# A change to a kernel

A Trainium2 kernel in Tile for eight cores. Each change is traced through the code before it is run; then its result is given, and at the end why.

## The inputs

From the reference program:

~~~python
kernel_name = 'mk_decoder_preln_d1_seqx_r2_f0b5b6'
~~~

The reference program's inputs, by name, type and shape, before any split over the cores:

~~~text
x: bfloat16 [2, 2048, 512]
ctx_1024: bfloat16 [2, 77, 512]
L0_attn_W_q: bfloat16 [512, 512]
L0_attn_W_k: bfloat16 [512, 512]
L0_attn_W_v: bfloat16 [512, 512]
L0_attn_W_o: bfloat16 [512, 512]
L0_ffn_weights: bfloat16 [512, 512]
L0_ffn_scale: bfloat16 [512]
L0_ffn_bias: bfloat16 [512]
~~~

## The kernel

This version passes the check below.

~~~python
import ml_dtypes
import numpy as np
import concourse.bass as bass
from concourse import mybir
B, S, D, H, DK, FC = 2, 2048, 512, 16, 32, 77
EPS = 1e-5
GELU_A = 0.044715
GELU_C = 1.5957691216057308
RC = 4.25
NPT = 18
NQ = 256
XCH = ((0, 0, 512), (1, 0, 512), (2, 0, 512), (3, 0, 256), (3, 256, 256))
OWNER = {0: (0, 0), 1: (0, 256), 2: (1, 0), 3: (1, 256), 4: (2, 0), 5: (2, 256), 6: (3, 0), 7: (4, 0)}
LAST = len(XCH) - 1
BLOCKS = [(0, (0, 1)), (1, (0, 1)), (0, (2,)), (1, (2,)), (0, (3,)), (1, (3,)), (2, (0, 1, 2, 3)), (3, (0, 1, 2, 3))]
BLOCKS += [(c, (4, 5)) for c in range(4)] + [(c, (6, 7)) for c in range(4)] + [(c, tuple(range(8))) for c in range(4, 8)]
def input_shard_spec():
    heads = (("core_b", "hbm"), None)
    return {
        "x": ("core_a", None, None),
        "ctx_1024": ("core_a", None, None),
        "L0_attn_W_q": heads,
        "L0_attn_W_k": heads,
        "L0_attn_W_v": heads,
    }
def _tables():
    inv = 1.0 / 10000.0 ** (np.arange(0, DK, 2, dtype=np.float32) / DK)
    ang = np.arange(S, dtype=np.float32)[None, :] * inv[:, None].astype(np.float32)
    cos = np.repeat(np.cos(ang), 2, axis=0)
    sin = np.repeat(np.sin(ang), 2, axis=0)
    sin[0::2] *= -1.0
    t = np.stack([np.tile(cos, (4, 1)), np.tile(sin, (4, 1))], axis=1)
    t = t.reshape(128, 2, 4, 512).transpose(2, 0, 1, 3)
    return np.ascontiguousarray(t).astype(np.float16)
class Clock:
    LAT = 0.2
    def __init__(self):
        self.t = {"pe": 0.0, "act": 0.0, "dve": 0.0, "pool": 0.0}
        self.mode = None
    def op(self, eng, cost, ready=0.0):
        start = max(self.t[eng], ready + self.LAT)
        self.t[eng] = start + cost
        return self.t[eng]
    def pe(self, cols, mode, ready=0.0):
        start = max(self.t["pe"] + (0.11 if mode != self.mode else 0.0), ready + self.LAT)
        self.mode = mode
        self.t["pe"] = start + cols / 1950.0
        return self.t["pe"]
def kernel(tc, ins, outs):
    nc = tc.nc
    bf, f32, f16, i32 = mybir.dt.bfloat16, mybir.dt.float32, mybir.dt.float16, mybir.dt.int32
    AF, ALU, ET = mybir.ActivationFunctionType, mybir.AluOpType, mybir.EngineType
    x, ctx = ins["x"], ins["ctx_1024"]
    out = outs[0]
    group = [list(range(8))]
    ck = Clock()
    rope_d = nc.inline_tensor(_tables(), name="rope_tables")
    cst = np.zeros((128, 256), np.float32)
    cst[:, :128] = np.eye(128)
    cst[np.arange(128), 128 + (np.arange(128) ^ 1)] = 1.0
    cst_d = nc.inline_tensor(cst.astype(ml_dtypes.bfloat16), name="const_mats")
    pid_pe = nc.tensor.partition_id()
    pid_sp = nc.sync.partition_id()
    slot0 = nc.tensor.snap((pid_pe // 4) * 4)
    tok0 = nc.sync.snap((pid_sp % 4) * 128)
    tok0s = nc.sync.snap((pid_sp % 4) * 64)
    with (
        tc.manual_schedule(engines={ET.PE, ET.Activation, ET.DVE, ET.Pool, ET.SP}),
        tc.sbuf_pool(name="const", bufs=1) as cp,
        tc.sbuf_pool(name="xin", bufs=2) as xp,
        tc.sbuf_pool(name="work", bufs=2) as wp,
        tc.sbuf_pool(name="once", bufs=1) as w1,
        tc.sbuf_pool(name="big", bufs=4) as bp,
        tc.sbuf_pool(name="od", bufs=4) as odp,
        tc.sbuf_pool(name="pt", bufs=NPT // 2) as pp,
        tc.psum_pool(name="ops", bufs=1) as ops,
        tc.psum_pool(name="mps", bufs=2) as mps,
    ):
        sps_pool = tc.psum_pool(name="sps", bufs=1)
        sps = sps_pool.__enter__()
        V_, A_, G_, T_ = nc.vector, nc.scalar, nc.gpsimd, nc.tensor
        xg = [bp.tile([128, 4, 512], bf, name="xg") for grp in range(4)]
        rope = [cp.tile([128, 2, 512], f16, name=f"rope{grp}") for grp in range(4)]
        cmat = cp.tile([128, 256], bf, name="cmat")
        ident, pswap = cmat[:, 0:128], cmat[:, 128:256]
        wraw = {nm: cp.tile([128, 512], bf, name=f"w{nm}") for nm in ("q", "k", "v")}
        A_.preload_act_table_set("natural_log_exp_and_others")
        def load_w(nm):
            nc.sync.dma_start(out=wraw[nm][:], in_=ins[f"L0_attn_W_{nm}"][:, :])
        for n in range(4):
            nc.sync.dma_start(out=xg[0][:, n, :], in_=x[0, n * 128 : (n + 1) * 128, :])
            if n == 0:
                nc.sync.dma_start(out=cmat[:], in_=cst_d[:, :])
        load_w("q")
        load_w("k")
        nc.sync.dma_start(out=rope[0][:], in_=rope_d[0])
        load_w("v")
        for grp in range(1, 4):
            nc.sync.dma_start(
                out=xg[grp][:],
                in_=x[0, grp * 512 : (grp + 1) * 512, :].rearrange("(n p) d -> p n d", p=128),
            )
            nc.sync.dma_start(out=rope[grp][:], in_=rope_d[grp])
        wo_raw = cp.tile([128, 4, 512], bf, name="wo_raw")
        nc.sync.dma_start(out=wo_raw[:], in_=ins["L0_attn_W_o"][:, :].rearrange("(n p) d -> p n d", p=128))
        wf_raw = cp.tile([128, 4, 512], bf, name="wf_raw")
        nc.sync.dma_start(out=wf_raw[:], in_=ins["L0_ffn_weights"][:, :].rearrange("(n p) d -> p n d", p=128))
        ctx_sb = cp.tile([FC, 512], bf, name="ctx_sb")
        nc.sync.dma_start(out=ctx_sb[:], in_=ctx[0, :, :])
        fscale = cp.tile([128, 4], bf, name="fscale")
        with nc.allow_non_contiguous_dma("small per-row scale"):
            nc.sync.dma_start(out=fscale[:], in_=ins["L0_ffn_scale"][:].rearrange("(n p) -> p n", p=128))
        biasb = cp.tile([128, 512], bf, name="biasb")
        nc.sync.dma_start(out=biasb[:], in_=ins["L0_ffn_bias"][:].unsqueeze(0).to_broadcast([128, 512]))
        xown = []
        for j, (grp, qo, nq) in enumerate(XCH):
            n = nq // 4
            t = cp.tile([n, 512], bf, name=f"xown{j}")
            off = tok0 if n == 128 else tok0s
            nc.sync.dma_start(out=t[:], in_=x[0, bass.ds(off + grp * 512 + qo, n), :])
            xown.append(t)
        dummy = cp.tile([128, 512], bf, name="dummy")
        V_.memset(dummy[:], 0.5)
        epsc = cp.tile([128, 1], f32, name="epsc")
        V_.memset(epsc[:], EPS)
        ones = cp.tile([128, 32], bf, name="ones")
        V_.memset(ones[:], 1.0)
        neghalf = cp.tile([128, 4], f32, name="neghalf")
        G_.memset(neghalf[:], -0.5)
        wtile = ops.tile([128, 2, NQ], f32, name="O")
        def warm(n):
            for _ in range(n):
                T_.matmul(wtile[:].rearrange("p a b -> p (a b)"), dummy[:, 0:128], dummy[:], start=True, stop=True)
        warm(8)
        xT = [cp.tile([128, 4, 512], bf, name=f"xT{grp}") for grp in range(4)]
        KT = [cp.tile([128, 512], bf, name=f"K{g}") for g in range(4)]
        QT = [cp.tile([128, 512], bf, name=f"Q{g}") for g in range(4)]
        V = [cp.tile([128, 4, 128], bf, name=f"V{grp}") for grp in range(4)]
        mv = [cp.tile([128, 4, 2], f32, name=f"mv{grp}") for grp in range(4)]
        nb = [cp.tile([128, 4], f32, name=f"nb{grp}") for grp in range(4)]
        rs = [cp.tile([128, 4], f32, name=f"rs{grp}") for grp in range(4)]
        def stats(grp, lo, hi):
            st = wp.tile([128, 2, 6], f32, name="st")
            for n in range(lo, hi):
                V_.bn_stats(st[:, n - lo, :], xg[grp][:, n, :])
            for n in range(lo, hi):
                V_.bn_aggr(mv[grp][:, n, :], st[:, n - lo, :])
        wT = {}
        def score_tile(three):
            return sps.tile([128, 3, 512], f32, name="s3") if three else sps.tile([128, 2, 512], f32, name="s2")
        def wtrans(nm):
            ps = score_tile(nm == "q")
            v = ps[:, 0:2, :].rearrange("p a b -> p (a b)").rearrange("p (d n) -> p d n", n=256)
            for dt in range(4):
                T_.matmul(v[:, dt, :], wraw[nm][:, dt * 128 : (dt + 1) * 128], cmat[:], start=True, stop=True)
            wT[nm] = cp.tile([128, 4, 256], bf, name=f"wT{nm}")
            return v, wT[nm]
        def ln_exp(grp, lo, hi):
            lv = wp.tile([128, 4], f32, name="lv")
            A_.activation(lv[:, lo:hi], mv[grp][:, lo:hi, 1], AF.Ln, bias=epsc[:, 0:1])
            A_.activation(rs[grp][:, lo:hi], lv[:, lo:hi], AF.Exp, scale=-0.5)
        xh = {}
        st23 = cp.tile([128, 2, 6], f32, name="st23")
        def normalise_x(eng, grp, n):
            t = wp.tile([128, 512], bf, name=f"xh{n % 2}")
            if eng is V_:
                V_.tensor_scalar(t[:], xg[grp][:, n, :], mv[grp][:, n, 0:1], rs[grp][:, n : n + 1], ALU.subtract, ALU.mult)
            else:
                G_.tensor_scalar(t[:], xg[grp][:, n, :], rs[grp][:, n : n + 1], nb[grp][:, n : n + 1], ALU.mult, ALU.add)
            xh[grp, n] = t
        def neg_mean_rstd(grp, lo, hi):
            G_.tensor_tensor(out=nb[grp][:, lo:hi], in0=mv[grp][:, lo:hi, 0], in1=rs[grp][:, lo:hi], op=ALU.mult)
            G_.tensor_scalar(nb[grp][:, lo:hi], nb[grp][:, lo:hi], -1.0, 0.0, ALU.mult, ALU.add)
        def group_rstd(grp, lo, hi):
            ve = wp.tile([128, 4], f32, name="ve")
            G_.tensor_scalar(ve[:, lo:hi], mv[grp][:, lo:hi, 1], 1.0, EPS, ALU.mult, ALU.add)
            G_.tensor_tensor(out=rs[grp][:, lo:hi], in0=ve[:, lo:hi], in1=neghalf[:, lo:hi], op=ALU.pow)
            neg_mean_rstd(grp, lo, hi)
        def rope_add(grp, t, dst, sl):
            r = wp.tile([128, 2, 256], bf, name="tt")
            V_.tensor_tensor(out=r[:], in0=t, in1=rope[grp][:, :, sl], op=ALU.mult)
            V_.tensor_tensor(out=dst[:, sl], in0=r[:, 0, :], in1=r[:, 1, :], op=ALU.add)
        def project(nm, t, grp, sl):
            for half in range(2):
                for dt in range(4):
                    T_.matmul(t[:, half, :], wT[nm][:, dt, half * 128 : half * 128 + 128], xT[grp][:, dt, sl], start=dt == 0, stop=dt == 3)
        def bank(t, i):
            return t[:, i, :].rearrange("p (a b) -> p a b", a=2)
        ha, hb = slice(0, 256), slice(256, 512)
        stats(0, 0, 2)
        ln_exp(0, 0, 2)
        psq, tq = wtrans("q")
        V_.bn_stats(st23[:, 0, :], xg[0][:, 2, :])
        normalise_x(V_, 0, 0)
        normalise_x(V_, 0, 1)
        A_.activation(tq[:], psq, AF.Copy)
        x01 = mps.tile([128, 2, 4, 128], bf, name="m")
        for n in range(2):
            for dt in range(4):
                T_.transpose(x01[:, n, dt, :], xh[0, n][:, dt * 128 : (dt + 1) * 128], ident)
        psk, tk = wtrans("k")
        A_.activation(tk[:], psk, AF.Copy)
        warm(3)
        V_.bn_stats(st23[:, 1, :], xg[0][:, 3, :])
        for n in range(2):
            V_.bn_aggr(mv[0][:, 2 + n, :], st23[:, n, :])
        group_rstd(0, 2, 4)
        for n in range(2):
            V_.tensor_copy(xT[0][:, :, n * 128 : (n + 1) * 128], x01[:, n, :, :])
        t2 = score_tile(True)
        t3 = score_tile(False)
        project("q", bank(t2, 0), 0, ha)
        normalise_x(V_, 0, 2)
        normalise_x(V_, 0, 3)
        rope_add(0, bank(t2, 0), QT[0], ha)
        project("k", bank(t3, 0), 0, ha)
        x23 = mps.tile([128, 2, 4, 128], bf, name="m")
        for n in range(2):
            for dt in range(4):
                T_.transpose(x23[:, n, dt, :], xh[0, 2 + n][:, dt * 128 : (dt + 1) * 128], ident)
        A_.activation(xT[0][:, :, 256:512].rearrange("p d (n t) -> p n d t", n=2), x23[:], AF.Copy)
        rope_add(0, bank(t3, 0), KT[0], ha)
        stats(1, 0, 2)
        group_rstd(1, 0, 2)
        ck.t.update(pe=0.0, act=0.0, dve=1.5, pool=1.5)
        k_ready = [0.0] + [1e9] * 7
        q_ready = [0.0] + [1e9] * 7
        v_ready = [1e9] * 8
        s_ready = [0.0, 0.0, 2.5] + [1e9] * 5
        psum = {"free": 0.0, "last": 0.0}
        def released(e):
            psum["free"], psum["last"] = psum["last"], e
            return e
        def evac(cost, e):
            return released(ck.op("dve", cost, e))
        def rotary_q(grp):
            p1 = mps.tile([128, 512], f32, name="m")
            for dt in range(4):
                if dt == 2:
                    yield 0.0, 1024, "hold"
                T_.matmul(p1[:], wT["q"][:, dt, 0:128], xT[grp][:, dt, :], start=dt == 0, stop=dt == 3)
                e = ck.pe(512, "f")
            ps = wp.tile([128, 512], bf, name="p1s")
            V_.tensor_copy(ps[:], p1[:])
            e = evac(0.65, e)
            t1 = wp.tile([128, 512], bf, name="t1")
            V_.tensor_tensor(out=t1[:], in0=ps[:], in1=rope[grp][:, 0, :], op=ALU.mult)
            ck.op("dve", 0.4)
            yield e, 512
            p2 = mps.tile([128, 512], f32, name="m")
            T_.matmul(p2[:], pswap, ps[:], start=True, stop=True)
            e = ck.pe(512, "f", e)
            t2 = wp.tile([128, 512], bf, name="t2")
            V_.tensor_tensor(out=t2[:], in0=p2[:], in1=rope[grp][:, 1, :], op=ALU.mult)
            e = evac(0.65, e)
            V_.tensor_tensor(out=QT[grp][:], in0=t1[:], in1=t2[:], op=ALU.add)
            e = ck.op("dve", 0.45)
            q_ready[2 * grp] = q_ready[2 * grp + 1] = e
        def v_half(hg):
            grp, o = hg // 2, 2 * (hg % 2)
            yield 0.0, 512
            ps = mps.tile([128, 2, 128], f32, name="m")
            for n in range(2):
                if n:
                    yield 0.0, 512, "hold"
                for dt in range(4):
                    T_.matmul(ps[:, n, :], xT[grp][:, dt, (o + n) * 128 : (o + n + 1) * 128], wT["v"][:, dt, :], start=dt == 0, stop=dt == 3)
                e = ck.pe(512, "f")
            V_.tensor_copy(V[grp][:, o : o + 2, :], ps[:])
            v_ready[hg] = evac(0.4, e)
        def rstd_of(hg):
            grp, o = hg // 2, 2 * (hg % 2)
            stats(grp, o, o + 2)
            group_rstd(grp, o, o + 2)
            s_ready[hg] = ck.op("pool", 1.3, ck.op("dve", 1.4))
        def normalised(hg, eng):
            grp, o = hg // 2, 2 * (hg % 2)
            for n in range(o, o + 2):
                normalise_x(eng, grp, n)
                e = ck.op("dve", 0.35, s_ready[hg]) if eng is V_ else ck.op("pool", 0.75, s_ready[hg])
            return e
        def turned(hg, e):
            grp, o = hg // 2, 2 * (hg % 2)
            yield e, 512
            ps = mps.tile([128, 4, 256], bf, name="m")
            for n in range(2):
                if n:
                    yield e, 512, "hold"
                for dt in range(4):
                    T_.transpose(ps[:, dt, n * 128 : (n + 1) * 128], xh[grp, o + n][:, dt * 128 : (dt + 1) * 128], ident)
                e2 = ck.pe(512, "f", e)
            V_.tensor_copy(xT[grp][:, :, o * 128 : o * 128 + 256], ps[:])
            x_ready[hg] = evac(0.65, e2)
        def rotated(nm, hg, pool):
            grp, o = hg // 2, 2 * (hg % 2)
            sl = slice(o * 128, o * 128 + 256)
            dst = KT[grp] if nm == "k" else QT[grp]
            if pool is mps:
                yield x_ready[hg], 1024
            else:
                yield x_ready[hg], 1024, "hold"
            pk = pool.tile([128, 2, 256], f32, name="m" if pool is mps else "O")
            for half in range(2):
                if half:
                    yield 0.0, 1024, "hold"
                for dt in range(4):
                    T_.matmul(pk[:, half, :], wT[nm][:, dt, half * 128 : half * 128 + 128], xT[grp][:, dt, sl], start=dt == 0, stop=dt == 3)
                e = ck.pe(1024, "f", x_ready[hg])
            rope_add(grp, pk[:], dst, sl)
            e = ck.op("dve", 0.65, e)
            if pool is mps:
                released(e)
            (k_ready if nm == "k" else q_ready)[hg] = ck.op("dve", 0.3)
        def keys(hg):
            yield from rotated("k", hg, mps)
        x_ready = [0.0] * 8
        def first_task():
            yield 0.3, 1024
            pk = mps.tile([128, 2, 256], f32, name="m")
            project("k", pk, 0, hb)
            e = ck.pe(2048, "f")
            rope_add(0, pk[:], KT[0], hb)
            evac(0.65, e)
            k_ready[1] = ck.op("dve", 0.3, e)
            e2 = normalised(2, G_)
            yield 0.3, 1024, "hold"
            pq = ops.tile([128, 2, NQ], f32, name="O")
            project("q", pq, 0, hb)
            e = ck.pe(2048, "f")
            rope_add(0, pq[:], QT[0], hb)
            q_ready[1] = ck.op("dve", 0.95, e)
            rstd_of(3)
            yield from turned(2, e2)
            n3 = normalised(3, G_)
            yield from rotated("k", 2, ops)
            yield from turned(3, n3)
            yield from rotated("k", 3, ops)
            rstd_of(4)
            yield from rotated("q", 2, mps)
            n4 = normalised(4, G_)
            yield from rotated("q", 3, ops)
            yield 0.0, 512
            ps = mps.tile([128, 4, 128], bf, name="m")
            for dt in range(4):
                T_.transpose(ps[:, dt, :], wraw["v"][:, dt * 128 : (dt + 1) * 128], ident)
            wT["v"] = cp.tile([128, 4, 128], bf, name="wTv")
            V_.tensor_copy(wT["v"][:], ps[:])
            e = evac(0.4, ck.pe(512, "f"))
            rstd_of(5)
            yield e, 0
            yield from v_half(0)
            yield from v_half(1)
            yield from turned(4, n4)
            n5 = normalised(5, G_)
            yield from v_half(2)
            yield from keys(4)
            rstd_of(6)
            yield from v_half(3)
            yield from turned(5, n5)
            n6 = normalised(6, G_)
            yield from v_half(4)
            yield from keys(5)
            rstd_of(7)
            yield from turned(6, n6)
            n7 = normalised(7, G_)
            yield from v_half(5)
            yield from keys(6)
            yield from turned(7, n7)
            yield from v_half(6)
            yield from keys(7)
            yield from v_half(7)
        def q_task(grp):
            yield 0.0, 1024
            yield from rotary_q(grp)
        late = {}
        def evac_t(dst, src, cols):
            V_.tensor_copy(dst, src)
            return evac(0.065 + cols * 0.52 / 1000, ck.t["pe"])
        def wo_task():
            woT = bp.tile([128, 4, 512], bf, name="xg")
            for g in range(4):
                yield 0.0, 512
                ps = mps.tile([128, 4, 128], bf, name="m")
                for m in range(4):
                    T_.transpose(ps[:, m, :], wo_raw[:, m, g * 128 : (g + 1) * 128], ident)
                ck.pe(512, "f")
                evac_t(woT[:, g, :], ps[:].rearrange("p a b -> p (a b)"), 512)
            late["woT"] = woT
        def wf_task():
            sg = bp.tile([128, 4, 512], bf, name="xg")
            sm = cp.tile([128, 4], f32, name="sgm")
            sst = cp.tile([128, 4, 6], f32, name="sst")
            smv = cp.tile([128, 4, 2], f32, name="smv")
            fs = cp.tile([128, 4], f32, name="fs32")
            V_.tensor_copy(fs[:], fscale[:])
            for n in range(4):
                G_.tensor_scalar(sg[:, n, :], wf_raw[:, n, :], 0.0, 2.0, ALU.is_ge, ALU.mult)
                e = ck.op("pool", 2.1)
            yield e, 0
            for n in range(4):
                V_.bn_stats(sst[:, n, :], sg[:, n, :])
                ck.op("dve", 0.65)
                yield ck.t["pe"] + 0.6, 0
            for n in range(4):
                V_.bn_aggr(smv[:, n, :], sst[:, n, :])
            V_.tensor_copy(sm[:], smv[:, :, 0])
            for n in range(4):
                V_.tensor_scalar(sg[:, n, :], sg[:, n, :], sm[:, n : n + 1], fs[:, n : n + 1], ALU.subtract, ALU.mult)
                e = ck.op("dve", 0.33)
                if n % 2:
                    yield ck.t["pe"] + 0.6, 0
            wfT = bp.tile([128, 4, 512], bf, name="xg")
            for dt in range(4):
                yield e, 512
                ps = mps.tile([128, 4, 128], bf, name="m")
                for n in range(4):
                    T_.transpose(ps[:, n, :], sg[:, n, dt * 128 : (dt + 1) * 128], ident)
                ck.pe(512, "f")
                evac_t(wfT[:, dt, :], ps[:].rearrange("p a b -> p (a b)"), 512)
            late["wfT"] = wfT
        def ctx_task():
            cm = cp.tile([FC, 1], f32, name="cm")
            cc = w1.tile([FC, 512], bf, name="cc")
            V_.tensor_reduce(out=cm[:], in_=ctx_sb[:], axis=mybir.AxisListType.X, op=ALU.add)
            V_.tensor_scalar(cm[:], cm[:], 1.0 / 512.0, None, ALU.mult)
            V_.tensor_scalar(cc[:], ctx_sb[:], cm[:, 0:1], None, ALU.subtract)
            yield ck.op("dve", 1.2), 512
            cT = cp.tile([128, 4, FC], bf, name="cT")
            ps = mps.tile([128, 4, 128], bf, name="m")
            for dt in range(4):
                T_.transpose(ps[:, dt, 0:FC], cc[:, dt * 128 : (dt + 1) * 128], ident[0:FC, 0:FC])
            ck.pe(512, "f")
            evac_t(cT[:], ps[:, :, 0:FC], 4 * FC)
            late["cT"] = cT
        fin = {}
        def tmp(shape, dt, final, name):
            return (fin["pool"] if final else mps).tile(shape, dt, name=name if final else "m")
        def row_rstd(src, n):
            st = wp.tile([128, 6], f32, name="lst")
            V_.bn_stats(st[:n], src)
            m = wp.tile([128, 2], f32, name="lmv")
            V_.bn_aggr(m[:n], st[:n])
            e = ck.op("dve", 0.75)
            r = wp.tile([128, 1], f32, name="lrs")
            ve = wp.tile([128, 1], f32, name="lve")
            G_.tensor_scalar(ve[:n], m[:n, 1:2], 1.0, EPS, ALU.mult, ALU.add)
            G_.tensor_tensor(out=r[:n], in0=ve[:n], in1=neghalf[:n, 0:1], op=ALU.pow)
            return r, ck.op("pool", 0.9, e)
        def transposed(src, n, final):
            ps = tmp([128, 4, 128], bf, final, "fxt")
            for dt in range(4):
                T_.transpose(ps[:, dt, :n], src[:n, dt * 128 : (dt + 1) * 128], ident[:n, :n])
            e = ck.pe(512, "f")
            xt = wp.tile([128, 4, 128], bf, name="lxt")
            if final:
                A_.activation(xt[:, :, :n], ps[:, :, :n], AF.Copy)
            else:
                V_.tensor_copy(xt[:, :, :n], ps[:, :, :n])
                e = evac(0.4, e)
            return xt, e
        def tail(j, rcv, ready, final):
            grp, qo, nq = XCH[j]
            n = nq // 4
            if not final:
                yield ready, 1024
            wo = tmp([128, 512], f32, final, "fwo")
            if final:
                T_.matmul(wo[:n], ident[:n, :n], xown[j][:], start=True, stop=False)
            for g in range(4):
                if g == 2 and not final:
                    yield 0.0, 1024, "hold"
                T_.matmul(wo[:n], rcv[:, bass.ds(slot0 + g, 1), :], late["woT"][:, g, :], start=g == 0 and not final, stop=g == 3)
                e = ck.pe(512, "f", ready)
            x1 = wp.tile([128, 512], bf, name="x1")
            if final:
                A_.activation(x1[:n], wo[:n], AF.Copy)
                r, er = row_rstd(wo[:n], n)
            else:
                V_.tensor_tensor(out=x1[:n], in0=wo[:n], in1=xown[j][:], op=ALU.add)
                e = evac(0.65, e)
                r, er = row_rstd(x1[:n], n)
            yield e, 512
            xt, e = transposed(x1, n, final)
            yield e, 400
            hp = tmp([128, FC], f32, final, "fsm")
            for dt in range(4):
                T_.matmul(hp[:n], xt[:, dt, :n], late["cT"][:, dt, :], start=dt == 0, stop=dt == 3)
            e = ck.pe(400, "f", e)
            g = wp.tile([128, FC], bf, name="g")
            if final or fin.get("gelu"):
                A_.activation(g[:n], hp[:n], AF.Gelu_apprx_tanh, scale=r[:n, 0:1])
                e = max(e, er) + 0.5
                released(e)
            else:
                h = wp.tile([128, FC], f32, name="h")
                V_.tensor_scalar(h[:n], hp[:n], r[:n, 0:1], None, ALU.mult)
                evac(0.15, max(e, er))
                u = wp.tile([128, FC], f32, name="u")
                V_.tensor_tensor(out=u[:n], in0=h[:n], in1=h[:n], op=ALU.mult)
                V_.scalar_tensor_tensor(out=u[:n], in0=u[:n], scalar=1.0 / GELU_A, in1=h[:n], op0=ALU.add, op1=ALU.mult)
                e = ck.op("dve", 0.5)
                while ck.t["act"] < e and not state.get("drain"):
                    yield max(e - 2.5, ck.t["pe"] + 0.15), 0
                A_.activation(u[:n], u[:n], AF.Exp, scale=-GELU_C * GELU_A)
                e = ck.op("act", 0.15, e)
                V_.tensor_scalar(u[:n], u[:n], 1.0, None, ALU.add)
                V_.reciprocal(u[:n], u[:n])
                V_.tensor_tensor(out=g[:n], in0=u[:n], in1=h[:n], op=ALU.mult)
                e = ck.op("dve", 1.0, e)
            if final:
                op = tmp([128, 512], f32, final, "fop")
                T_.matmul(op[:n], ident[:n, :n], x1[:n], start=True, stop=False)
            yield e, 128
            gp = tmp([128, 128], bf, final, "fsm")
            T_.transpose(gp[:FC, :n], g[:n], ident[:n, :n])
            gT = wp.tile([128, 128], bf, name="gT")
            V_.tensor_copy(gT[:FC, :n], gp[:FC, :n])
            e = evac(0.15, ck.pe(128, "f", e))
            yield e, 512
            if not final:
                op = tmp([128, 512], f32, final, "fop")
            T_.matmul(op[:n], gT[:FC, :n], ctx_sb[:], start=not final, stop=True)
            e = ck.pe(512, "f", e)
            x2 = wp.tile([128, 512], bf, name="x2")
            if final:
                A_.activation(x2[:n], op[:n], AF.Copy)
                r, er = row_rstd(op[:n], n)
            else:
                V_.tensor_tensor(out=x2[:n], in0=op[:n], in1=x1[:n], op=ALU.add)
                e = evac(0.65, e)
                r, er = row_rstd(x2[:n], n)
            yield e, 512
            xt, e = transposed(x2, n, final)
            while "wfT" not in late:
                yield ck.t["pe"] + 0.5, 0
            yield e, 1024
            yp = tmp([128, 512], f32, final, "fwo")
            for dt in range(4):
                if dt == 2:
                    yield 0.0, 1024, "hold"
                T_.matmul(yp[:n], xt[:, dt, :n], late["wfT"][:, dt, :], start=dt == 0, stop=dt == 3)
                e = ck.pe(512, "f", e)
            y = wp.tile([128, 512], bf, name="y")
            V_.scalar_tensor_tensor(out=y[:n], in0=yp[:n], scalar=r[:n, 0:1], in1=biasb[:n], op0=ALU.mult, op1=ALU.add)
            evac(0.65, max(e, er))
            V_.tensor_scalar(y[:n], y[:n], 100.0, -100.0, ALU.min, ALU.max)
            yo = xp.tile([n, 512], bf, name=f"yo{n}")
            V_.tensor_tensor(out=yo[:], in0=x2[:n], in1=y[:n], op=ALU.add)
            ck.op("dve", 0.6)
            ev = (xp if n == 64 else w1).tile([n, 8, 512], bf, name=f"ev{n}")
            with tc.collective(replica_groups=group, shared_outs=[ev[:]], sems=1) as cc:
                cc.remote_dma_broadcast_einops(ev[:], yo[:], remote_sem=cc.sems[0], repeat="R p f -> S p R f")
                cc.wait_inc(cc.sems[0], 16, acquire=[ev[:]])
            t0 = grp * 512 + qo
            for b in range(2):
                nc.sync.dma_start(out=out[b, t0 : t0 + nq, :].rearrange("(r p) f -> p r f", p=n), in_=ev[:, 4 * b : 4 * b + 4, :])
        def warm_tail(k):
            if "warm" not in fin:
                fin["warm"] = fin["pool"].tile([128, 512], f32, name="fwarm")
            for _ in range(k):
                T_.matmul(fin["warm"][:], dummy[:, 0:128], dummy[:], start=True, stop=True)
        def pool_reciprocal(o, e):
            z = odp.tile([128, NQ], f32, name="rz")
            t = w1.tile([128, NQ], f32, name="rt")
            V_.tensor_scalar(z[:].bitcast(i32), o.bitcast(i32), 0x7FFFFFFF, None, ALU.bitwise_xor)
            e = ck.op("dve", 0.33, e)
            mul = lambda a, b, c: G_.tensor_tensor(out=a, in0=b, in1=c, op=ALU.mult)
            mul(t[:], o, z[:])
            G_.tensor_scalar(t[:], t[:], 1.0, -2.0 * RC, ALU.mult, ALU.add)
            mul(z[:], z[:], t[:])
            mul(t[:], o, z[:])
            G_.tensor_scalar(t[:], t[:], 1.0, 2.0 * RC * RC, ALU.mult, ALU.add)
            mul(z[:], z[:], t[:])
            return z, ck.op("pool", 3.5, e)
        snd = {}
        def normalise(c, o, e):
            X, off = OWNER[c]
            n = XCH[X][2] // 4
            if X not in snd:
                snd[X] = xp.tile([128, 8, n], bf, name=f"snd{n}")
            dst = [snd[X][:, lo + off // n : lo + (off + NQ) // n, :].rearrange("p a b -> p (a b)") for lo in (0, 4)]
            if c < 5:
                w, e = pool_reciprocal(o[:, 1, :], e)
                G_.tensor_tensor(out=w[:], in0=o[:, 0, :], in1=w[:], op=ALU.mult)
                for d in dst:
                    G_.tensor_scalar(d, w[:], -1.0 / RC**4, 0.0, ALU.mult, ALU.add)
                e = ck.op("pool", 1.5, e)
            else:
                r = w1.tile([128, NQ], f32, name="rcp")
                if X < LAST:
                    V_.reciprocal(r[:], o[:, 1, :])
                    e = ck.op("dve", 1.7, e)
                else:
                    lr = w1.tile([128, NQ], f32, name="lr")
                    A_.activation(lr[:], o[:, 1, :], AF.Ln)
                    A_.activation(r[:], lr[:], AF.Exp, scale=-1.0)
                    A_.preload_act_table_set("gelu_apprx_tanh_and_others")
                    fin["gelu"] = True
                V_.tensor_tensor(out=dst[0], in0=o[:, 0, :], in1=r[:], op=ALU.mult)
                V_.tensor_copy(dst[1], dst[0])
                e = ck.op("dve", 0.55, e)
            return e
        def exchange(X, e):
            n = XCH[X][2] // 4
            rcv = xp.tile([128, 8, n], bf, name=f"rcv{n}")
            with tc.collective(replica_groups=group, shared_outs=[rcv[:]], sems=1) as cc:
                cc.remote_dma_broadcast_einops(rcv[:], snd[X][:], remote_sem=cc.sems[0], rearrange="R p S f -> S p R f")
                cc.wait_inc(cc.sems[0], 16, acquire=[rcv[:]])
            tasks.append(tail(X, rcv, e + 2.5, X == LAST))
        tasks = [first_task(), q_task(2), wo_task(), ctx_task(), wf_task(), q_task(3)]
        Ptile, exp_end = {}, {}
        avq = []
        state = {"O": None, "o_free": 0.0, "width": 1}
        od, begun = {}, set()
        left = {X: sum(len(k) for c, k in BLOCKS if OWNER[c][0] == X) for X in range(len(XCH))}
        parts = {c: sum(1 for d, _ in BLOCKS if d == c) for c, _ in BLOCKS}
        active = []
        def heads():
            while len(active) < state["width"] and tasks:
                advance([tasks.pop(0), None], new=True)
            held = [a for a in active if len(a[1]) > 2]
            return held or active
        def advance(a, new=False):
            try:
                a[1] = next(a[0])
                if new:
                    active.append(a)
            except StopIteration:
                if not new:
                    active.remove(a)
        def ready_at(a):
            w = a[1]
            return w[0] if len(w) > 2 or w[1] == 0 else max(w[0], psum["free"])
        def av_ready(c, kp, first, last):
            e = max(exp_end[c, kp], v_ready[kp])
            return max(e, state["o_free"]) if first else e
        def emit_av():
            c, kp, first, last = avq.pop(0)
            e = av_ready(c, kp, first, last)
            X, off = OWNER[c]
            if first:
                state["O"] = ops.tile([128, 2, NQ], f32, name="O")
            O = state["O"]
            kg = kp // 2
            for which in range(2):
                for f in range(2):
                    kn = 2 * (kp % 2) + f
                    for h in range(4):
                        lhsT = V[kg][:, kn, 32 * h : 32 * h + 32] if which == 0 else ones[:]
                        T_.matmul(
                            O[32 * h : 32 * h + 32, which, :], lhsT, Ptile[c, kp, h][:, f, :],
                            start=first and f == 0 and which == 0, stop=last and f == 1, tile_position=(0, 32 * h), skip_group_check=True,
                        )
                    e2 = ck.pe(NQ, "c", e)
            if not last:
                left[X] -= 1
                return
            left[X] -= 1
            if X == LAST:
                exchange(X, normalise(c, O, e2))
                return
            if c not in od:
                od[c] = odp.tile([128, 2, NQ], f32, name="od")
            if c in begun:
                V_.tensor_tensor(out=od[c][:], in0=O[:], in1=od[c][:], op=ALU.add)
            else:
                V_.tensor_copy(od[c][:], O[:])
            begun.add(c)
            state["o_free"] = e2 = ck.op("dve", 0.65, e2)
            parts[c] -= 1
            if parts[c] == 0:
                e2 = normalise(c, od[c], e2)
            if left[X] == 0:
                exchange(X, e2)
        def fill(limit, AVMAX):
            kind = None
            while True:
                now = ck.t["pe"]
                if now >= limit:
                    return
                hs = heads()
                slack = SLACK
                fit = [a for a in hs if ready_at(a) + ck.LAT <= now + 0.05 and now + a[1][1] / 1950.0 + 0.1 <= limit + slack]
                av_ok = avq and av_ready(*avq[0]) + ck.LAT <= now + 0.05 and now + 0.64 <= limit + slack
                if kind == "av" and len(avq) <= 7:
                    fit = [a for a in fit if a[1][1] == 0 or len(a[1]) > 2 or now + a[1][1] / 1950.0 + 0.1 <= limit]
                if kind == "f" and len(avq) <= 7:
                    av_ok = av_ok and now + 0.64 <= limit
                if av_ok and len(avq) > AVMAX:
                    emit_av()
                    kind = "av"
                elif fit:
                    kind = "f" if fit[0][1][1] else kind
                    advance(fit[0])
                elif av_ok:
                    kind = "av"
                    emit_av()
                else:
                    nxt = [ready_at(a) for a in hs] + ([av_ready(*avq[0])] if avq else [])
                    nxt = [v for v in nxt if now < v + ck.LAT < limit]
                    if not nxt:
                        return
                    ck.t["pe"] = min(nxt) + ck.LAT
        SLACK = 0.6
        hist = []
        units = []
        for c, kps in BLOCKS:
            for kp in kps:
                for h in range(4):
                    units.append((c, kp, h, kp == kps[0], kp == kps[-1]))
        u1, nbatch = 0, 0
        while u1 < len(units):
            u0, size = u1, 2 if nbatch % 2 else 3
            u1, nbatch = u0 + size, nbatch + 1
            state["width"] = 2 if u0 >= 100 else 1
            AVMAX = 5 if u0 < 110 else 3
            batch = units[u0:u1]
            while True:
                need = max(max(k_ready[kp], q_ready[c]) for c, kp, _, _, _ in batch)
                now = ck.t["pe"]
                if need <= now + 0.3:
                    break
                hs = heads()
                if hs and ready_at(hs[0]) <= now + 0.05 and (need > 1e8 or now + hs[0][1][1] / 1950.0 <= need + 0.3):
                    advance(hs[0])
                elif avq and av_ready(*avq[0]) <= now and now + 0.65 <= need:
                    emit_av()
                else:
                    ck.t["pe"] = min([need] + [ready_at(a) for a in hs[:1] if ready_at(a) > now + 0.05])
            nb_ = len(batch)
            s = score_tile(size == 3)
            sv = s[:].rearrange("p b (f n) -> p b f n", f=2)
            for f in range(2):
                for i, (c, kp, h, _, _) in enumerate(batch):
                    kn, qo = 2 * (kp % 2) + f, NQ * (c % 2)
                    T_.matmul(
                        sv[:, i, f, :], KT[kp // 2][32 * h : 32 * h + 32, kn * 128 : (kn + 1) * 128], QT[c // 2][32 * h : 32 * h + 32, qo : qo + NQ],
                        start=True, stop=True, tile_position=(32 * h, 0),
                    )
            e = ck.pe(2 * NQ, "r", hist[-2] if len(hist) > 1 else 0.0)
            pt = pp.tile([128, size, 2, NQ], bf, name=f"pt_{size}")
            A_.activation(pt[:, :nb_], sv[:, :nb_], AF.Exp, scale=DK ** -0.5)
            e = ck.op("act", 0.051 + 0.4267 * nb_, e)
            hist.append(e)
            for i, (c, kp, h, first, last) in enumerate(batch):
                Ptile[c, kp, h] = pt[:, i]
                if h == 3:
                    exp_end[c, kp] = e
                    avq.append((c, kp, first, last))
            while len(avq) > (NPT * 5) // 8 - 3:
                if v_ready[avq[0][1]] > 1e8:
                    advance(heads()[0])
                else:
                    emit_av()
            if u1 >= len(units):
                break
            fill(hist[-2] + ck.LAT if len(hist) > 1 else ck.t["pe"], AVMAX)
        state["drain"], state["width"] = True, 3
        sps_pool.__exit__(None, None, None)
        fin_pool = tc.psum_pool(name="fps", bufs=1)
        fin["pool"] = fin_pool.__enter__()
        while avq or heads():
            now = ck.t["pe"]
            hs = heads()
            hs = [a for a in hs if len(a[1]) > 2] or sorted(hs, key=lambda a: not a[0].gi_frame.f_locals.get("final"))
            fit = [a for a in hs if len(a[1]) > 2 or ready_at(a) <= now + 0.2]
            if avq and av_ready(*avq[0]) <= now + 0.2:
                emit_av()
            elif fit:
                advance(fit[0])
            else:
                nxt = min([ready_at(a) for a in hs] + [av_ready(*v) for v in avq[:1]])
                if nxt > now + 0.5:
                    warm_tail(1)
                    ck.t["pe"] += 0.27
                else:
                    ck.t["pe"] = nxt
        fin_pool.__exit__(None, None, None)
~~~

## The check

Each version is built for the chip and then run in the instruction-level simulator with its race detector on. The run must end, and the outputs must be finite and agree with the reference within bounds. A version can fail by a data race, a semaphore race, a deadlock, NaN or inf, wrong values, a read of memory that it has not written, or a refusal by the build. The simulator fills memory that was never written with NaN and refuses most reads of bytes that still belong to an earlier tile. Tile gives a tile its slot at its first write; tiles of one tag take their slots in the order in which the code first writes them, while other ready work may be reordered; a deadlock over slots is found when the kernel is built.

## Change 1, to the kernel above

~~~diff
--- before.py
+++ after.py
@@ -712,7 +712,7 @@
         while u1 < len(units):
             u0, size = u1, 2 if nbatch % 2 else 3
             u1, nbatch = u0 + size, nbatch + 1
-            state["width"] = 2 if u0 >= 100 else 1
+            state["width"] = 3 if u0 >= 100 else 1
             AVMAX = 5 if u0 < 110 else 3
             batch = units[u0:u1]
             while True:
~~~

### Trace

1. The diff has one hunk. `state["width"] = 2 if u0 >= 100` becomes `3 if u0 >= 100`. No operand, shape, tag or semaphore changes. It alters how many generators `heads()` keeps in `active`, and so the emitted order of instructions using `mps` tag "m" (2 slots), the `wp` tags (2 each), `bp` "xg" (4), `xp` and `w1`.

2. When does it act? BLOCKS holds 16 key-pair entries, then 8, 8 and 32: 64 entries, 256 units. Batches alternate 3 and 2, so u0 = 0, 3, 5, ..., 100 and batch 40 is the first affected. Unit 100 is c=0, kp=7. Earlier batches are untouched. The drain already sets `state["width"] = True, 3` through its tuple assignment, so only units 100 to 255 differ.

3. Can three tasks hold three "m" tiles? Every yield with an unevacuated "m" tile carries "hold": the `dt == 2` yield in `rotary_q`, the `if n` yields in `v_half` and `turned`, `if half` in `rotated`, and `g == 2` and `dt == 2` in `tail`. `heads()` returns `held or active`, so only the holder advances. Initial advances on a pop stop at non-hold yields. At most one task holds an open "m" tile, and `emit_av` uses "O" only. This closes.

4. Can "O" collide? `rotated(..., ops)` and `pq` belong to `first_task` alone, long before unit 100. Later tasks never touch `ops`.

5. Tag "xg": xg0 to xg3, then woT, sg and wfT. `wf_task` writes sg on its pop, perhaps earlier relative to woT than before. The four xg tiles are last read in `normalised(7, G_)`, before key half 7, which unit 100 needs; afterwards three tiles are live in four slots. The need loop may pop q2 and wo before k_ready[7], but wo only transposes into one slot and xg0 was released early. This closes.

6. Is `late["woT"]` present when a tail reads it? The task order is first, q2, wo, ctx, wf, q3, tail0. With width 3, tail0 is popped only with at most two earlier tasks active. wo yields `0.0, 512` and precedes ctx, wf and q3 in `active`; `advance(fit[0])` and `advance(hs[0])` favour it, so it finishes before those costing as much. `late["cT"]` is read several yields later, and ctx has one long step. `late["wfT"]` has its own `while "wfT" not in late` loop. No KeyError follows.

7. Do the q tasks overflow `wp`? `p1s` and `t1` survive `yield e, 512`, but only q2 and q3 use them: two tiles, two slots.

8. Tails: `x1`, `lxt`, `lrs`, `g`, `gT`, `x2`, and `h` with `u` across the act-wait loop, live over non-hold yields. One tail needs one of each at a time, so two tails fit. Three interleaved tails would place a third `x1` write on the in-order Vector queue before the first tail's `x2` read, a cycle. Can three coexist before the drain? tail0 appears after c=1 ends (unit 112 plus AV lag), tail1 after unit 128, tail2 after unit 192, tail3 after unit 224.

9. Test the gap: units 115 to 195 are about 32 batches of 1.12 us by `0.051 + 0.4267 * nb_`. Scores take 0.26, AV about 0.33, mode changes about 0.3, leaving near 0.23 us per batch, some 7 us. Work ahead of tail0's end is q2 1.3, wo 1.0, ctx 0.3, wf 1.0, q3 1.3 and tail0 3.1: 8 us, part of it before unit 115. tail0 is earlier in `active`, so it is favoured. Three tails at once therefore look unlikely, though this is an estimate of the modelled clock. Later, tails 2 and 3 number two, and the old width already admitted both.

10. Exchange buffers: `rcv128` has two slots for X=0, 1, 2; tail0 reads its slot in its first matmuls, well before `exchange(2)`. `ev128` is written and sent to `out` within one step. Every core emits the same order, so each collective's semaphore pairing stays.

11. Can the emitting loops spin? In the need loop hs[0] is the oldest task; with `need > 1e8` it is advanced. wf never waits for a tail, and a tail awaiting wfT sits behind wf. It ends.

12. The riskiest access is a third live `x1`; the unit distance between `exchange(0)` and `exchange(2)` closes it, by estimate. The forecast is a pass, with a slot deadlock as the residual fault.

Verdict before the run: it passes the check (chance of passing: 77 in 100).

### Result

The version deadlocked.

~~~text
concourse.bass_interp.DeadlockException: Deadlock detected!
Tile x1_2988 (needed by I-2989, InstActivation from kernel.py::476) is waiting for a slot of tag 'x1' (without tag= or offset=, a tile's tag is its name) of pool 'work' (bufs=2); all of that tag's slots are held by x1_2611, x1_2902.
If the tiles on a line above must be live at the same time, raise bufs= for their tag or give some of them another tag.
Core 0, ins I-2991, InstBNStats from kernel.py::440 deadlocked waiting for instruction I-2989, InstActivation from kernel.py::476 to complete in instruction I-2991
Core 0, ins I-2993, InstBNStatsAggregate from kernel.py::442 deadlocked waiting for instruction I-2991, InstBNStats from kernel.py::440 to complete in instruction I-2993
Core 0, ins I-2996, InstTensorScalarPtr from kernel.py::446 deadlocked waiting for instruction I-2993, InstBNStatsAggregate from kernel.py::442 to complete in instruction I-2996
Core 0, ins I-2997, InstTensorTensor from kernel.py::447 deadlocked waiting for instruction I-2996, InstTensorScalarPtr from kernel.py::446 to complete in instruction I-2997
Core 0, ins I-2999, InstMatmult from kernel.py::452 deadlocked waiting for instruction I-2989, InstActivation from kernel.py::476 to complete in instruction I-2999
Core 0, ins I-3000, InstMatmult from kernel.py::452 deadlocked waiting for instruction I-2989, InstActivation from kernel.py::476 to complete in instruction I-3000
Core 0, ins I-3000, InstMatmult from kernel.py::452 deadlocked waiting for instruction I-2999, InstMatmult from kernel.py::452 to start in instruction I-3000
Core 0, ins I-3001, InstMatmult from kernel.py::452 deadlocked waiting for instruction I-2999, InstMatmult from kernel.py::452 to start in instruction I-3001
Core 0, ins I-3001, InstMatmult from kernel.py::452 dead
~~~

## Trying a fix

The message's first line says `x1_2988`, written by I-2989, finds both slots of `x1` in pool `work` held by `x1_2611` and `x1_2902`. An `InstActivation` writes `x1` only in the `final` branch of `tail`, so two ordinary tails hold the slots. Each still has its `x2` addition, reading `x1`, to come; the drain puts the final tail first. Step 8 looked for three tails only before the drain. The changed width lets older tasks overlap differently there, likely leaving two tails unfinished. The final tail is queued last and `active` holds at most three, so two slots serve the ordinary pair. Its own slot is needed for every tag live over a yield: `x1`, `lxt`, `lrs`, `g`, `gT`, `x2`. Slots of the idle tags `t1`, `tt`, `lv`, `xh0`, `xh1`, `t2` supply that without space.

~~~diff
--- before.py
+++ after.py
@@ -436,5 +436,5 @@
         def tmp(shape, dt, final, name):
             return (fin["pool"] if final else mps).tile(shape, dt, name=name if final else "m")
-        def row_rstd(src, n):
+        def row_rstd(src, n, rname="lrs"):
             st = wp.tile([128, 6], f32, name="lst")
             V_.bn_stats(st[:n], src)
@@ -442,5 +442,5 @@
             V_.bn_aggr(m[:n], st[:n])
             e = ck.op("dve", 0.75)
-            r = wp.tile([128, 1], f32, name="lrs")
+            r = wp.tile([128, 1], f32, name=rname)
             ve = wp.tile([128, 1], f32, name="lve")
             G_.tensor_scalar(ve[:n], m[:n, 1:2], 1.0, EPS, ALU.mult, ALU.add)
@@ -452,5 +452,5 @@
                 T_.transpose(ps[:, dt, :n], src[:n, dt * 128 : (dt + 1) * 128], ident[:n, :n])
             e = ck.pe(512, "f")
-            xt = wp.tile([128, 4, 128], bf, name="lxt")
+            xt = wp.tile([128, 4, 128], bf, name="tt" if final else "lxt")
             if final:
                 A_.activation(xt[:, :, :n], ps[:, :, :n], AF.Copy)
@@ -472,8 +472,8 @@
                 T_.matmul(wo[:n], rcv[:, bass.ds(slot0 + g, 1), :], late["woT"][:, g, :], start=g == 0 and not final, stop=g == 3)
                 e = ck.pe(512, "f", ready)
-            x1 = wp.tile([128, 512], bf, name="x1")
+            x1 = wp.tile([128, 512], bf, name="t1" if final else "x1")
             if final:
                 A_.activation(x1[:n], wo[:n], AF.Copy)
-                r, er = row_rstd(wo[:n], n)
+                r, er = row_rstd(wo[:n], n, "lv")
             else:
                 V_.tensor_tensor(out=x1[:n], in0=wo[:n], in1=xown[j][:], op=ALU.add)
@@ -487,5 +487,5 @@
                 T_.matmul(hp[:n], xt[:, dt, :n], late["cT"][:, dt, :], start=dt == 0, stop=dt == 3)
             e = ck.pe(400, "f", e)
-            g = wp.tile([128, FC], bf, name="g")
+            g = wp.tile([128, FC], bf, name="xh0" if final else "g")
             if final or fin.get("gelu"):
                 A_.activation(g[:n], hp[:n], AF.Gelu_apprx_tanh, scale=r[:n, 0:1])
@@ -514,5 +514,5 @@
             gp = tmp([128, 128], bf, final, "fsm")
             T_.transpose(gp[:FC, :n], g[:n], ident[:n, :n])
-            gT = wp.tile([128, 128], bf, name="gT")
+            gT = wp.tile([128, 128], bf, name="xh1" if final else "gT")
             V_.tensor_copy(gT[:FC, :n], gp[:FC, :n])
             e = evac(0.15, ck.pe(128, "f", e))
@@ -522,8 +522,8 @@
             T_.matmul(op[:n], gT[:FC, :n], ctx_sb[:], start=not final, stop=True)
             e = ck.pe(512, "f", e)
-            x2 = wp.tile([128, 512], bf, name="x2")
+            x2 = wp.tile([128, 512], bf, name="t2" if final else "x2")
             if final:
                 A_.activation(x2[:n], op[:n], AF.Copy)
-                r, er = row_rstd(op[:n], n)
+                r, er = row_rstd(op[:n], n, "lv")
             else:
                 V_.tensor_tensor(out=x2[:n], in0=op[:n], in1=x1[:n], op=ALU.add)
~~~

The final tail no longer competes for the six tags, and at most two ordinary tails share their two slots. The borrowed tags' x normalisation, rotary and q work ends before the drain; every borrowed tile fits its slot, so the space total stays unchanged. The modelled clock does not depend on tags, so the emitted order stays the same. The remaining risk is a fault behind the first one, perhaps in the exchange buffers; a pass is more likely. Chance of passing: 86 in 100.

The patched version passed the check.

The run confirms that the final tail can proceed on the borrowed tags with width 3 kept, though it was not run on a chip. The patch cures the fault for the check. Only `x1` was shown short of slots: "Its own slot is needed for every tag live over a yield" is unproven for the other five, as no hunk was tested alone. "at most two ordinary tails share their two slots" holds only once the final tail is active: before that pop, width 3 admits three ordinary tails, and nothing in the patch bounds them.

## Why change 1 failed

The rule that decides the case is in the check's text and the message: a live tile keeps its slot, and a third tile of a tag with `bufs=2` waits. `if not final: yield ready, 1024` is skipped by the final tail, so the pop in `heads()` at once emits its `x1` write. `bn_stats` on the Vector engine waits for that write, and the older tails' `x2` adds, emitted later on the same engine, likely sit behind it. Before the change only emission progress protected these lines: fewer than two older tails can have held `x1` at that pop.

On a chip. The build stops while the instructions are being ordered, so no program exists and nothing reaches a chip.

The trace in hindsight. Step 8 found the right hazard, three live `x1` tiles, but listed only tail0 to tail3. `XCH` has five entries, so a fifth tail follows unit 255. Step 9 then said "Later, tails 2 and 3 number two, and the old width already admitted both", and step 12 rested the pass on the distance between `exchange(0)` and `exchange(2)`. Neither visited the drain, where `exchange(X, normalise(c, O, e2))` adds the final tail. Step 2 had already shut it out: "so only units 100 to 255 differ" is false, because tasks still unfinished after the last unit carry the changed order into the drain, although the drain's width is the same.

Step 3's "Initial advances on a pop stop at non-hold yields" missed what precedes that yield: the final tail writes `x1` on the pop itself.

The printed code shows that the triple is possible, since the drain's width was 3 before the change too. The run shows that width 3 from unit 100 on brings it about, and foreseeing that needs the `Clock` arithmetic followed to the end.

To carry over. When a change lets more generators interleave, count the live tiles of each tag through the last task and the drain, including what a task writes before its first yield, against `bufs`.
